# A change to a kernel

A Trainium2 kernel in raw Bass for eight cores. Each change is traced through the code before it is run; then its result is given, and at the end why.

## The inputs

From the reference program:

~~~python
kernel_name = 'mk_conv_seq_d1_conv_nchw256_4ce75c'
_drawn_inputs = setup_inputs
def setup_inputs(seed: int = 0):
    np.random.seed(seed)
    _w = jnp.asarray
    def _rec_inputs():
        import jax
        import jax.numpy as jnp
        _gk = jax.random.key(seed)
        x = -0.0002928 + 1 * jax.random.normal(jax.random.fold_in(_gk, 1), (4, 256, 64, 64), jnp.float32)
        return x
    x = _rec_inputs()
    def _L0_conv_setup():
        import jax, jax.numpy as jnp
        import numpy as np
        EPS = 1e-05
        key = jax.random.key(seed)
        ks = jax.random.split(key, 6)
        B, C, H, W = (4, 256, 64, 64)
        Cr = C // 4
        return {'x': jax.random.normal(ks[0], (B, C, H, W), dtype=jnp.float32), 'gamma': jax.random.normal(ks[1], (1,), dtype=jnp.float32), 'w1': jax.random.normal(ks[2], (Cr, C), dtype=jnp.float32) * 0.05, 'b1': jax.random.normal(ks[3], (Cr,), dtype=jnp.float32) * 0.05, 'w2': jax.random.normal(ks[4], (C, Cr), dtype=jnp.float32) * 0.05, 'b2': jax.random.normal(ks[5], (C,), dtype=jnp.float32) * 0.05}
    _L0_conv_all = _L0_conv_setup()
    _L0_conv_in = {k: v for k, v in _L0_conv_all.items() if k in ('gamma', 'w1', 'b1', 'w2', 'b2', )}
    del _L0_conv_all
    return {
        "x": x,
        "L0_conv_gamma": _L0_conv_in["gamma"],
        "L0_conv_w1": _L0_conv_in["w1"],
        "L0_conv_b1": _L0_conv_in["b1"],
        "L0_conv_w2": _L0_conv_in["w2"],
        "L0_conv_b2": _L0_conv_in["b2"],
    }
def setup_inputs(seed=0):
    import zlib
    import numpy as np
    out = dict(_drawn_inputs(seed))
    spreads = {}
    factors = {'L0_conv_w1': 3.122}
    for name, (base, spread) in spreads.items():
        noise = np.random.default_rng([zlib.crc32(name.encode()), seed]).standard_normal(out[name].shape)
        drawn = base * np.exp(spread * noise) if base else spread * noise
        out[name] = jnp.asarray(drawn.astype(out[name].dtype))
    for name, factor in factors.items():
        out[name] = (out[name] * factor).astype(out[name].dtype)
    return out
~~~

## The kernel

This version passes the check below. Parts that the changes do not touch are left out, as marked.

~~~python
import math
from collections import namedtuple
from contextlib import ExitStack
import numpy as np
import concourse.bass as bass
from concourse import mybir
F32 = mybir.dt.float32
F16 = mybir.dt.float16
I32 = mybir.dt.int32
ALU = mybir.AluOpType
ACT = mybir.ActivationFunctionType
AX = mybir.AxisListType
CORES = 8
P = 128
BLK = 512
TPB = BLK // P
RING = 4
# ... lines 18 to 21 left out
EPS = 1e-5
# ... lines 23 to 27 left out
Tile = namedtuple("Tile", "k kind row blk t v acc first last o kept taken pair bank before")
GROUP = 2
PAIR_TILES = 2
def block_order(NB):
    QB = NB // 2
    columns = [b for i in range(QB) for b in (i, QB + i)]
    return [columns[1], columns[0]] + columns[2:]
def tile_order(NB, NT, CH, slots):
    QB, QT = NB // 2, NT // 2
    tiles, accs = [], []
# ... lines 38 to 42 left out
    def add(kind, row, blk, t, pv=False, first=False, last=False, kept=(), taken=(), pair=None):
        nonlocal v, o
        other = kind == "other"
        k = len(tiles)
        bank = k % RING if own0 is None else (k - own0) % (RING - 1)
        tiles.append(Tile(k, kind, row, blk, t, v if pv else None, len(accs) if pv else None, first, last,
                          o if other else None, kept, taken, pair, bank, holds.get(bank)))
        holds[bank] = tiles[-1]
# ... lines 51 to 53 left out
    for g in range((NT - QT) // GROUP):
        for blk in columns if g else block_order(NB):
            inside = [c for c in range((blk - QB) * TPB, (blk - QB + 1) * TPB) if c >= 0]
            for t in range(GROUP):
                taken = tuple((c, unit[c, g]) for c in inside if c < g * GROUP)
                later = sorted({c // PAIR_TILES for c in inside if c >= (g + 1) * GROUP})
                kept = list(zip(later, sorted(free.pop() for _ in later)))
                unit.update({(g * GROUP + t, pair): slot for pair, slot in kept})
                add("other", QT + g * GROUP + t, blk, t, blk < QB, t == 0, t == GROUP - 1, kept=tuple(kept), taken=taken)
            if blk < QB:
                accs.append(blk)
            for c in inside:
                if c < g * GROUP:
# ... lines 67 to 72 left out
    for p in range(len(pairs) + 1):
        if p < len(pairs):
            i, j = pairs[p]
            for t in range(TPB):
                add("direct", i * TPB + t, j, t, True, t == 0, t == TPB - 1, pair=p)
            accs.append(j)
        if p >= 1:
            i, j = pairs[p - 1]
            for t in range(TPB):
                add("flip", j * TPB + t, i, t, True, t == 0, t == TPB - 1, pair=p - 1)
            accs.append(i)
    own0 = len(tiles)
    for i in range(QB):
        for t in range(TPB):
            add("direct", i * TPB + t, i, t, True, t == 0, t == TPB - 1)
        accs.append(i)
    return tiles, accs
def attention_gate_kernel(nc, xt, xq, gamma, w1t, b1, w2t, b2, out):
    NB, _, _, C = xt.shape
    N = NB * BLK
    NT = N // P
    QB, QT = NB // 2, NT // 2
    NQ = N // 2
    R = w1t.shape[1]
    CH = C // P
    assert CH == 2 and NB == 8 and GROUP == 2
    KEEP_SLOTS = 32
    KEEP_COLS = PAIR_TILES * P
    tiles, accs = tile_order(NB, NT, CH, KEEP_SLOTS)
    prepared = block_order(NB)
    place = {b: idx for idx, b in enumerate(prepared)}
    TILES = len(tiles)
    by_v = [tile for tile in tiles if tile.v is not None]
    others = [tile for tile in tiles if tile.o is not None]
    ends = {tile.k: tile for tile in by_v if tile.last}
    keeping = {tile.k: n for n, tile in enumerate(tile for tile in tiles if tile.kept)}
    OTHERS = len(others)
    PER_GROUP = GROUP * NB
# ... lines 111 to 115 left out
    BY_ACT = 3
# ... lines 117 to 120 left out
    for tile in by_v:
        if tile.v >= len(by_v) - Z_LATE:
            continue
        z_copy[tile.v] = tile.t % Z_COPIES
        z_prior[tile.v] = newest.get((tile.blk, z_copy[tile.v]))
        newest[tile.blk, z_copy[tile.v]] = tile.v
    def column(row):
        return place[row // TPB] * TPB + row % TPB
    with ExitStack() as ctx:
        def sb(name, shape, dt):
            return ctx.enter_context(nc.sbuf_tensor(name, shape, dt))
        def sem(name):
            return ctx.enter_context(nc.semaphore(name))
        xh = sb("xh", [P, NT, CH, P], F16)
        xl = sb("xl", [P, NT, CH, P], F16)
        xTh = sb("xTh", [P, NT, C], F16)
        xTl = sb("xTl", [P, NT, C], F16)
        store = sb("store", [P, EXP_SLOTS, BLK], F32)
        x_in = store[:, 0:NB * TPB * C // BLK, :].rearrange("p s n -> p (s n)").rearrange("p (i t c) -> p i t c", i=NB, t=TPB)
# ... lines 140 to 144 left out
        s_wide = weight[:, 0:QB * BLK // 2].bitcast(F16).rearrange("p (i t j) -> p i t j", i=QB, t=TPB)
        found = cacc[:].rearrange("p k n -> p (k n)").bitcast(F16).rearrange("p (t k j) -> p t k j", t=NT, k=CH)
        zsum = sb("zsum", [P, Z_COPIES, NQ], F32)
        shift = sb("shift", [P, NQ], F16)
        TURN_SLOTS = 3
        keep = sb("keep", [P, KEEP_SLOTS, KEEP_COLS], F32)
        xTn = keep[:, 0:TURN_SLOTS * TPB * C // KEEP_COLS, :].rearrange("p s n -> p (s n)").rearrange(
            "p (u t c) -> p u t c", u=TURN_SLOTS, t=TPB)
# ... lines 153 to 160 left out
        identh = sb("identh", [P, P], F16)
# ... lines 162 to 165 left out
        stats = sb("stats", [P, NT, 6], F32)
        mv = sb("mv", [P, NT, 2], F32)
        ve = sb("ve", [P, NT], F32)
        half = sb("half", [P, NT], F32)
        r0 = sb("r0", [P, NT], F32)
        r1 = sb("r1", [P, NT], F32)
        r2 = sb("r2", [P, NT], F32)
        r3 = sb("r3", [P, NT], F32)
        rs = sb("rs", [P, NT], F32)
        offset = sb("offset", [P, BY_ACT * TPB], F32)
        negm = sb("negm", [P, TPB], F32)
        d1 = sb("d1", [P, NT], F32)
        scol = sb("scol", [P, NT], F32)
        nbias = sb("nbias", [P, NT], F32)
        vmin = sb("vmin", [P, 1], F32)
        low = sb("low", [1, 1], F32)
        flag = sb("flag", [1, 1], I32)
        smax = sb("smax", [P, NB], F32)
        srow = sb("srow", [P, NT], F32)
        z_part = sb("z_part", [P, 2, GROUP, NB], F32)
        z_row = sb("z_row", [P, 2, GROUP], F32)
        rz_row = sb("rz_row", [P, 2, GROUP], F32)
# ... lines 188 to 190 left out
        w_pair = sb("w_pair", [P, NT, 2], F16)
# ... lines 192 to 209 left out
        ps = ctx.enter_context(nc.psum_tensor("ps", [P, 8, BLK], F32))
        ACC = RING
        SIDE = RING - 1
        SUM_BANK, MIN_BANK = 7, 6
        W_COL, H_COL, Z_COL = TPB, TPB + NT, TPB + NT + 1
        def side_bank(i):
            return SIDE if i < QB - 1 else 1
        def acc_bank(n):
            return ACC + CH * (n % 2)
        passed = sem("passed")
        x_ld = [sem(f"x_ld{i}") for i in range(NB)]
        par_in = sem("par_in")
        consts = sem("consts")
        par_done = sem("par_done")
        st_done = sem("st_done")
# ... lines 225 to 244 stand in the diff
        turned_ps = sem("turned_ps")
        wide_ps = sem("wide_ps")
        shift_across = [sem(f"shift_across{i}") for i in range(1, QB)]
        shift_done = sem("shift_done")
# ... lines 249 to 252 left out
        mx_s = sem("mx_s")
        mx_done = sem("mx_done")
        mx_chain = sem("mx_chain")
# ... lines 256 to 260 left out
        mx_free = sem("mx_free")
# ... lines 262 to 293 left out
        z_ps = sem("z_ps")
        ez_done = sem("ez_done")
        y_ld = [sem(f"y_ld{j}") for j in range(QB)]
        y_done = sem("y_done")
# ... lines 298 to 305 stand in the diff
            i = tile.o // GROUP + BY_ACT
# ... lines 307 to 314 stand in the diff
            return z_added[v % E_SLOTS], 16 * (v // E_SLOTS + 1)
        def wait_apart(eng, *waits):
            for s, value in waits:
                eng.wait_ge(s, value)
            eng.sem_inc(passed, 1)
        z_wide = e_ring[:, by_v[-1].v % E_SLOTS, :]
        def copies_by(tile):
            if tile.pair is not None:
                return len(keeping) + tile.pair * TPB + tile.t + 1
            return len(keeping) + PAIRS * TPB + tile.blk * (TPB - 1) + min(tile.t + 1, TPB - 1)
        def cols(blk):
            return slice(blk * BLK, (blk + 1) * BLK)
        def channels(x, k, row, n):
            return x[:, row:row + n, k, :]
        def wide(frm):
            return frm.rearrange("p (t j) -> p t j", j=P)
        @block.sync
        def _(sp):
            for i, b in enumerate(prepared):
                sp.dma_start(x_in[:, i], xt[b]).then_inc(x_ld[i], 16)
            sp.dma_start(w1T[:], w1t.rearrange("(k p) r -> p k r", p=P)).then_inc(par_in, 16)
            sp.dma_start(w2T[:], w2t).then_inc(par_in, 16)
            sp.dma_start(b1c[:], b1.rearrange("(r a) -> r a", a=1)).then_inc(par_in, 16)
# ... lines 338 to 353 stand in the diff
            for j in range(QB):
                sp.dma_start(y[:, j], xq[j]).then_inc(y_ld[j], 16)
            for j in range(QB):
                for k in range(CH):
                    wait_apart(sp, (y_done, j * CH + k + 1))
                    sp.dma_start(out[j][:, k], y[:, j, k]).then_inc(y_out, 16)
            sp.wait_ge(y_out, 16 * CH * QB)
        @block.gpsimd
        def _(pool):
            nc.gpsimd.memset(identf[:], 0.0).then_inc(consts, 1)
            nc.gpsimd.memset(half[:], -0.5).then_inc(consts, 1)
            nc.gpsimd.memset(ones[:], 1.0).then_inc(consts, 1)
            nc.gpsimd.memset(ones16[:], 1.0).then_inc(consts, 1)
            nc.gpsimd.memset(zones[:], float(2.0 ** -Z_DOWN)).then_inc(consts, 1)
            nc.gpsimd.memset(zones16[:], float(2.0 ** -Z_DOWN)).then_inc(consts, 1)
# ... lines 369 to 400 stand in the diff
                wait_apart(pool, (e_done, v + 1), prior)
# ... lines 402 to 430 stand in the diff
                                                scale=rs[:, n:n + 1])
                last.then_inc(norm_act, 1)
# ... lines 433 to 445 stand in the diff
                act.wait_ge(xs_ps, 1)
# ... lines 447 to 466 stand in the diff
                pair, slot = tile.kept[0]
                n = len(tile.kept)
                a = (pair * PAIR_TILES % TPB) * P
                step = tile.kept[1][1] - slot if n > 1 else 1
                to = keep[:, slot:slot + step * (n - 1) + 1:step, :]
                frm = ps[:, tile.bank, a:a + n * KEEP_COLS].rearrange("p (s n) -> p s n", s=n)
                nc.scalar.copy(to, frm).then_inc(copy_done, 1)
            def row_exps(tile):
# ... lines 475 to 480 left out
                elif tile.o < PER_GROUP:
                    act.wait_ge(*normalised(tile.o // 2))
                if g >= 2 and tile.o % PER_GROUP == 0:
                    act.wait_ge(zrow_done, g - 1)
                n = column(tile.row)
                nc.scalar.activation(store[:, tile.o % EXP_SLOTS, :], ps[:, tile.bank, :], ACT.Exp,
                                     bias=nbias[:, n:n + 1], scale=float(2.0 ** (-2 * XS)),
                                     accum_out=z_part[:, g % 2, tile.t, tile.blk:tile.blk + 1]).then_inc(row_exp, 1)
            def keep_scores(tile):
                act.wait_ge(s_ready, tile.k + 1)
                act.wait_ge(sub_done, tile.v + 1)
                if tile.pair is not None:
                    nc.scalar.copy(s_mem[:, tile.pair % 2, tile.t, :], ps[:, tile.bank, :]).then_inc(copy_done, 1)
                elif tile.t < TPB - 1:
                    later = slice((tile.t + 1) * P, BLK)
                    nc.scalar.copy(s_mem[:, tile.blk % 2, tile.t, later], ps[:, tile.bank, later]).then_inc(copy_done, 1)
# ... lines 497 to 502 left out
                    act.wait_ge(el_done, v - E_SLOTS + 1)
                    act.wait_ge(*added(v - E_SLOTS))
                nc.scalar.activation(e_ring[:, v % E_SLOTS, :], t_ring[:, v % EXPONENTS, :], ACT.Exp).then_inc(e_done, 1)
            def high_weight(j):
# ... lines 507 to 515 stand in the diff
                    exps(tile.v)
                if tile.kind == "other":
                    row_exps(tile)
# ... lines 519 to 525 stand in the diff
                if 0 <= tile.k - (OWN0 - 2 * NB) < NB:
                    high_weight(tile.k - (OWN0 - 2 * NB))
                if tile.k == OWN0 + 2:
                    act.wait_ge(wcol_ps, 1)
                    nc.scalar.copy(w_pair[:, :, 0], ps[:, SIDE, W_COL:W_COL + NT]).then_inc(wh_done, 1)
            act.wait_ge(zb_done, QB)
            act.wait_ge(el_done, by_v[-1].v + 1)
            nc.scalar.copy(z_wide, ps[:, side_bank(QB - 1), :]).then_inc(zw_done, 1)
# ... lines 534 to 541 left out
        def _(dve):
            count = [0]
            def chained(ins):
# ... lines 545 to 551 left out
                last.then_inc(st_done, 1)
            def variances(i):
                dve.wait_ge(st_done, i + 1)
# ... lines 555 to 564 stand in the diff
                dve.wait_ge(ve_done, n + 1)
                chained(nc.vector.tensor_tensor(r1[:, s], r0[:, s], r0[:, s], ALU.mult))
                chained(nc.vector.tensor_tensor(r2[:, s], r1[:, s], ve[:, s], ALU.mult))
                chained(nc.vector.tensor_scalar(r3[:, s], r2[:, s], -0.5 * 2 ** XS, 1.5 * 2 ** XS, ALU.mult, ALU.add))
                chained(nc.vector.tensor_tensor(rs[:, s], r3[:, s], r0[:, s], ALU.mult))
            def tokens(to, i):
                for t in range(TPB):
                    n = i * TPB + t
                    last = nc.vector.tensor_scalar(to[:, t, :], x_in[:, i, t, :], mv[:, n, 0:1], rs[:, n:n + 1],
# ... lines 574 to 602 stand in the diff
            chained(nc.vector.reciprocal(d1[:], ve[:]))
            nc.vector.tensor_scalar(nbias[:], d1[:], C * EPS, ES * math.log(2.0) - C, ALU.mult, ALU.add)
            nc.vector.tensor_scalar(scol[:], d1[:], -C * EPS, C - ES * math.log(2.0), ALU.mult, ALU.add)
            dve.wait_ge(vminT, 1)
            nc.vector.tensor_reduce(low[:], ps[0:1, MIN_BANK, 0:P], AX.X, ALU.min).then_inc(fchain, 1)
            dve.wait_ge(fchain, 1)
            nc.vector.tensor_scalar(flag[:], low[:], VAR_SAFE, None, ALU.is_lt).then_inc(flag_done, 1)
            wait_apart(dve, (flag_done, 1))
            search = dve.alloc_register("search_dve")
# ... lines 612 to 624 stand in the diff
                        dve.wait_ge(mx_turn, i)
                        dve.wait_ge(mx_xh, i)
                    tokens(searched, i).then_inc(mx_norm, 1)
# ... lines 628 to 653 stand in the diff
                nc.vector.tensor_copy(s_wide[:, i], scol[:, n:n + TPB].unsqueeze(2).broadcast_to([P, TPB, P])
                                      ).then_inc(wide_done, 1)
            def sub(tile):
                dve.wait_ge(s_ready, tile.k + 1)
                if tile.o is not None and tile.o < PER_GROUP and tile.t == 0:
                    dve.wait_ge(*((shift_across[tile.blk - 1], 16) if tile.blk else (shift_done, 1)))
                if tile.v >= EXPONENTS:
                    dve.wait_ge(e_done, tile.v - EXPONENTS + 1)
                nc.vector.scalar_tensor_tensor(t_ring[:, tile.v % EXPONENTS, :], ps[:, tile.bank, :], float(2.0 ** (-2 * XS)),
                                               shift[:, cols(tile.blk)], ALU.mult, ALU.subtract).then_inc(sub_done, 1)
            def low_part(v):
# ... lines 665 to 667 left out
                nc.vector.tensor_tensor(el_ring[:, v % RING, :], e_ring[:, v % E_SLOTS, :], eh_ring[:, v % RING, :],
                                        ALU.subtract).then_inc(el_done, 1)
            def add_context(tile):
                n, bank = tile.acc, acc_bank(tile.acc)
                dve.wait_ge(pv_done, tile.v + 1)
                to = cacc[:, :, cols(tile.blk)]
                if n < QB:
                    nc.vector.tensor_copy(to, ps[:, bank:bank + CH, :]).then_inc(acc_done, 1)
                else:
                    dve.wait_ge(acc_done, n)
                    nc.vector.tensor_tensor(to, to, ps[:, bank:bank + CH, :], ALU.add).then_inc(acc_done, 1)
            def row_sums(g):
                dve.wait_ge(row_exp, (g + 1) * PER_GROUP)
                nc.vector.tensor_reduce(z_row[:, g % 2, :], z_part[:, g % 2], AX.X, ALU.add).then_inc(zrow_done, 1)
# ... lines 682 to 684 left out
            def add_weight(tile):
                g = tile.o // PER_GROUP
                to = weight[:, cols(tile.blk)]
# ... lines 688 to 690 left out
                if g == 0 and tile.t == 0:
                    nc.vector.tensor_scalar(to, frm, rz_row[:, 0, 0:1], None, ALU.mult).then_inc(w_done, 1)
                else:
                    nc.vector.scalar_tensor_tensor(to, frm, rz_row[:, g % 2, tile.t:tile.t + 1], to, ALU.mult, ALU.add
                                                   ).then_inc(w_done, 1)
            def whole_sums(i):
                for s in range(Z_COPIES):
                    dve.wait_ge(*added(newest[i, s]))
                nc.vector.tensor_tensor(zsum[:, 0, cols(i)], zsum[:, 0, cols(i)], zsum[:, 1, cols(i)], ALU.add
                                        ).then_inc(zt_done, 1)
            def own_sums(i):
# ... lines 702 to 704 left out
                nc.vector.tensor_scalar(rz_pair[:, 0, :], rz[:], float(2.0 ** (ZS - Z_DOWN)), None, ALU.mult).then_inc(rchain, 1)
                dve.wait_ge(rchain, 3 * i + 2)
                nc.vector.scalar_tensor_tensor(rz_pair[:, 1, :], rz[:], float(2.0 ** (ZS - Z_DOWN)), rz_pair[:, 0, :],
                                               ALU.mult, ALU.subtract).then_inc(rchain, 1)
# ... lines 709 to 714 left out
            def normalise_context(i):
# ... lines 716 to 723 left out
                for k in range(CH):
                    to = cacc[:, k, cols(i)]
                    nc.vector.scalar_tensor_tensor(to, to, float(2.0 ** -(XS + ZS)), by, ALU.mult, ALU.mult,
                                                   accum_out=csum[:, k, i:i + 1]).then_inc(cn_done, 1)
            def last_context():
                dve.wait_ge(pv_done, by_v[-1].v + 1)
                for k in range(CH):
                    nc.vector.scalar_tensor_tensor(t_ring[:, k, :], ps[:, acc_bank(len(accs) - 1) + k, :], float(2.0 ** -(XS + ZS)),
                                                   z_wide, ALU.mult, ALU.mult,
                                                   accum_out=csum[:, k, QB:QB + 1]).then_inc(cn_done, 1)
            def low_weight(j):
# ... lines 735 to 743 stand in the diff
                if tile is not None and tile.v is not None:
                    sub(tile)
                after = k - LAG - OWN0
# ... lines 747 to 750 left out
                if waiting is not None:
                    low_part(waiting)
                waiting = tile.v if tile is not None else None
# ... lines 754 to 763 stand in the diff
                w = k - PAIR0 + OTHERS if tile is None or tile.o is None else tile.o
                if 0 <= w - W_LAG < OTHERS:
                    add_weight(others[w - W_LAG])
                if w % PER_GROUP == 0 and 1 <= w // PER_GROUP <= GROUPS:
                    row_sums(w // PER_GROUP - 1)
                if 0 <= k - 1 - (OWN0 - 2 * NB) < NB:
                    low_weight(k - 1 - (OWN0 - 2 * NB))
                if k == OWN0 + 3:
                    dve.wait_ge(wh_done, 1)
                    nc.vector.tensor_tensor(w_pair[:, :, 1], ps[:, SIDE, W_COL:W_COL + NT], w_pair[:, :, 0], ALU.subtract
                                            ).then_inc(wp_done, 1)
                if k == OWN0 + TPB + CH:
                    dve.wait_ge(o_ps, 1)
                    nc.vector.tensor_reduce(osum[:], ps[:, SIDE, 0:2 * CH].rearrange("p (k a) -> p k a", k=CH),
                                            AX.X, ALU.add).then_inc(gchain, 1)
# ... lines 779 to 781 left out
                    nc.vector.scalar_tensor_tensor(base[:], osum[:], float(2.0 ** -XS), xsum[:], ALU.mult, ALU.add
# ... lines 783 to 791 left out
            nc.vector.tensor_reduce(ctot[:], csum[:, :, 0:QB], AX.X, ALU.add).then_inc(gchain, 1)
            dve.wait_ge(gchain, 3)
            nc.vector.tensor_tensor(pool_in[:], ctot[:], base[:], ALU.add).then_inc(pin_done, 1)
            last_context()
            dve.wait_ge(cn_done, (QB + 1) * CH)
            to = cacc[:, :, cols(QB - 1)]
            nc.vector.tensor_tensor(to, to, t_ring[:], ALU.add).then_inc(cn_last, 1)
            dve.wait_ge(ez_done, CH)
            nc.vector.tensor_scalar(ez1[:], ez[:], 1.0, None, ALU.add).then_inc(gchain, 1)
# ... lines 801 to 804 left out
            nc.vector.tensor_scalar(gcw[:], cw[:], gam[:], None, ALU.mult).then_inc(gchain, 1)
            dve.wait_ge(gchain, 6)
            for j in range(QB):
# ... lines 808 to 810 left out
                for k in range(CH):
                    nc.vector.scalar_tensor_tensor(y[:, j, k, :], cacc[:, k, cols(j)], gcw[:, k:k + 1], y[:, j, k, :],
                                                   ALU.mult, ALU.add).then_inc(y_done, 1)
        @block.tensor
        def _(pe):
            def sums_x(i):
                pe.wait_ge(x_ld[i], 16)
                for t in range(0, TPB, CH):
                    last = nc.tensor.matmul(ps[0:1, SUM_BANK, :], ones[:], x_in[:, i, t:t + CH, :].rearrange("p t c -> p (t c)"),
                                            start=(i == 0 and t == 0), stop=(i == NB - 1 and t == TPB - CH))
# ... lines 821 to 829 stand in the diff
                before = tile.before
                if before is None:
                    return
                if before.kind == "other":
                    pe.wait_ge(row_exp, before.o + 1)
                if before.kept:
                    pe.wait_ge(copy_done, keeping[before.k] + 1)
                if before.kind == "direct":
# ... lines 838 to 866 stand in the diff
                    kept = [keep[:, unit, :] for _, unit in tile.taken]
                    copies = sum(1 for at in keeping if at < tile.k - tile.o % PER_GROUP)
                else:
                    kept = [s_mem[:, tile.blk % 2, u, :] for u in range(tile.t if tile.pair is None else 0)]
                    copies = copies_by(tile) - (tile.t < TPB - 1)
                new = len(kept) * P
                if new < BLK:
                    for k in range(CH):
                        for a, c in ((xh, xh), (xh, xl), (xl, xh)):
                            last = nc.tensor.matmul(wide(ps[:, slot, new:]), a[:, tile.row, k, :],
                                                    channels(c, k, tile.blk * TPB + len(kept), TPB - len(kept)),
                                                    start=(k == 0 and a is xh and c is xh), stop=(k == CH - 1 and a is xl))
                if kept:
                    pe.wait_ge(copy_done, copies)
                for i, scored in enumerate(kept):
                    last = nc.tensor.transpose(ps[:, slot, i * P:(i + 1) * P], scored[:, tile.t * P:(tile.t + 1) * P], identf[:])
                last.then_inc(s_ready, 1)
# ... lines 884 to 890 left out
            def context(tile):
                bank = acc_bank(tile.acc)
                pe.wait_ge(el_done, tile.v + 1)
# ... lines 894 to 905 stand in the diff
                                                start=(tile.first and a is xTh and c is eh_ring),
                                                stop=(tile.last and c is el_ring))
                last.then_inc(pv_done, 1)
# ... lines 909 to 928 left out
            def spread_sums(i):
                pe.wait_ge(rz_done, i + 1)
                for t in range(TPB):
                    for a in range(2):
                        last = nc.tensor.matmul(ps[:, side_bank(i), t * P:(t + 1) * P], rz_wide[:, a, t, :], identh[:],
                                                start=(a == 0), stop=(a == 1))
                last.then_inc(zb_done, 1)
            def weight_columns():
                pe.wait_ge(wl_cast, NB)
                pe.wait_ge(sub_done, tiles[OWN0 - 1].v + 1)
                for t in range(NT):
# ... lines 940 to 943 left out
            def other_sums(k, part):
                pe.wait_ge(wp_done, 1)
                o = 2 * k
                for t in range(part * QT, (part + 1) * QT):
                    nc.tensor.matmul(ps[:, SIDE, o:o + 2], xTh[:, t, k * P:(k + 1) * P], w_pair[:, t, :],
                                     start=(t == 0), stop=False)
                    nc.tensor.matmul(ps[:, SIDE, o:o + 1], xTl[:, t, k * P:(k + 1) * P], w_pair[:, t, 0:1],
                                     start=False, stop=(t == NT - 1))
            def token_sums():
                for k in range(CH):
                    for t in range(CH):
                        last = nc.tensor.matmul(ps[:, SIDE, 2 * CH + k:2 * CH + k + 1], x_row[0:1, t, k * P:(k + 1) * P],
                                                ones[0:1, :], start=(t == 0), stop=(t == CH - 1))
# ... lines 957 to 980 stand in the diff
                    for k in range(CH):
                        for t in range(TPB):
                            last = nc.tensor.transpose(ps[:, ACC + k, t * P:(t + 1) * P], searched[:, t, k * P:(k + 1) * P],
                                                       identf[:])
                    last.then_inc(mx_turn, 1)
                with pe.Fori(0, NT) as r:
                    for u in range(QB):
                        pe.wait_ge(mx_free, 1)
                        pe.sem_inc(mx_free, -1)
                        for j in range(2):
                            for k in range(CH):
# ... lines 992 to 1001 stand in the diff
                    if tiles[k].kind == "flip":
                        flipped(tiles[k])
                    else:
                        scores(tiles[k])
# ... lines 1006 to 1010 left out
                done = tiles[k - LAG] if k >= LAG else None
# ... lines 1012 to 1039 left out
def kernel(x, L0_conv_gamma, L0_conv_w1, L0_conv_b1, L0_conv_w2, L0_conv_b2):
# ... lines 1041 to 1043 left out
    B, C, H, W = x.shape
    N = H * W
    NB, QB, CH = N // BLK, N // BLK // 2, C // P
# ... lines 1047 to 1054 left out
    for core in range(CORES):
        b, h = divmod(core, CORES // B)
        tokens = np.roll(x[b].reshape(C, N), -h * (N // 2), axis=1)
        xt = np.ascontiguousarray(tokens.reshape(C, NB, TPB, P).transpose(1, 3, 2, 0))
# ... lines 1059 to 1069 left out
~~~

## The check

Each version is built for the chip and then run in the instruction-level simulator with its race detector on. The run must end, and the outputs must be finite and agree with the reference within bounds. A version can fail by a data race, a semaphore race, a deadlock, NaN or inf, wrong values, a read of memory that it has not written, or a refusal by the build. The simulator fills memory that was never written with NaN and refuses most reads of bytes that still belong to an earlier tile. The race detector takes semaphore waits and drains, with what follows from them, as order. Queue order serves between TensorE's matmuls and transposes, except in the row-tile case below; on another engine it does not order a compute instruction's write after an earlier compute instruction's read, whatever the distance. It also counts as data races, when nothing orders them, two engines on one PSUM bank and 32-partition quadrant, reads included; two matmuls from different row tiles of one tiling mode into one bank and quadrant; and two Pool instructions in which different Q7 cores both read or both write the same 16 partitions, the cores being counted from each operand's start partition. A wait on an engine's compute instruction covers its earlier compute instructions. Most reads of SBUF or PSUM bytes last written under another tensor's name are refused, padding included.

## Change 1, to the kernel above

~~~diff
--- before.py
+++ after.py
@@ -225,20 +225,17 @@
         ag_done = sem("ag_done")
         ve_done = sem("ve_done")
         pow_done = sem("pow_done")
-        rs_done = sem("rs_done")
         rs_pool = sem("rs_pool")
         pchain = sem("pchain")
         norm_act = sem("norm_act")
         norm_done = sem("norm_done")
-        xTh_act = sem("xTh_act")
-        xTh_pool = sem("xTh_pool")
+        xTh_done = sem("xTh_done")
         xTl_done = sem("xTl_done")
         xs_ps = sem("xs_ps")
         xsum_done = sem("xsum_done")
         xrow_done = sem("xrow_done")
-        xh_done = sem("xh_done")
         xl_done = sem("xl_done")
-        xh_across = [sem(f"xh_across{i}") for i in range(2, NB)]
+        xh_across = [sem(f"xh_across{i}") for i in range(NB)]
         xl_across = [sem(f"xl_across{i}") for i in range(2, NB)]
         dchain = sem("dchain")
         wide_done = sem("wide_done")
@@ -298,8 +295,8 @@
         cn_last = sem("cn_last")
         y_out = sem("y_out")
         block = ctx.enter_context(nc.Block())
-        CHUNKS = [0, 1, 2, 4, 6, 8]
-        ACT_CASTS = BY_ACT + 1
+        CHUNKS = [0, 1, 2, 3, 5, 8]
+        POOL_ROOTS = 3
         def prepares(tile):
             if tile.o is None or tile.o >= PER_GROUP or tile.t != GROUP - 1:
                 return 0
@@ -307,8 +304,6 @@
             return i if BY_ACT < i < NB else 0
         def normalised(i):
             return (norm_act, i + 1) if i < BY_ACT else (norm_done, i - BY_ACT + 1)
-        def cast(i):
-            return (xTh_act, i + 1) if i < ACT_CASTS else (xTh_pool, i - ACT_CASTS + 1)
         def chunk(n):
             return slice(CHUNKS[n] * TPB, CHUNKS[n + 1] * TPB)
         def added(v):
@@ -338,16 +333,18 @@
             with nc.allow_non_contiguous_dma(reason="a few hundred bytes"):
                 sp.dma_start(b2c[:], b2.rearrange("(k p) -> p k", p=P)).then_inc(par_in, 16)
             sp.dma_start(gam[:], gamma.rearrange("(a g) -> a g", a=1).broadcast_to([P, 1])).then_inc(par_in, 16)
-            for i in range(2, NB):
+            for i in range(NB):
                 n = prepared[i] * TPB
-                wait_apart(sp, cast(i))
+                wait_apart(sp, (xTh_done, i + 1))
                 sp.dma_start_transpose(xh[:, n:n + TPB].rearrange("p t k j -> p (t k) j"),
-                                       xTh[:, n:n + TPB, :].rearrange("p t c -> p (t c)")).then_inc(xh_across[i - 2], 16)
+                                       xTh[:, n:n + TPB, :].rearrange("p t c -> p (t c)")).then_inc(xh_across[i], 16)
+                if i < 2:
+                    continue
                 if i - 1 < QB:
                     wait_apart(sp, (wide_done, i))
                     sp.dma_start_transpose(shift[:, cols(i - 1)].rearrange("p (t j) -> p t j", t=TPB),
                                            s_wide[:, i - 1].rearrange("p t j -> p (t j)")).then_inc(shift_across[i - 2], 16)
-                wait_apart(sp, (xTl_done, i + 1))
+                wait_apart(sp, (xTl_done, TPB * (i + 1)))
                 sp.dma_start_transpose(xl[:, n:n + TPB].rearrange("p t k j -> p (t k) j"),
                                        xTl[:, n:n + TPB, :].rearrange("p t c -> p (t c)")).then_inc(xl_across[i - 2], 16)
             wait_apart(sp, (w_done, OTHERS))
@@ -369,32 +366,35 @@
             pool.wait_ge(consts, 6)
             nc.gpsimd.affine_select(out=identf[:], in_=identf[:], compare_op=ALU.not_equal, fill=1.0, base=0,
                                     pattern=[[-1, P]], channel_multiplier=1).then_inc(consts, 1)
+            def guarded(n):
+                pool.wait_ge(ag_done, CHUNKS[n + 1])
+                s = chunk(n)
+                nc.gpsimd.tensor_scalar(ve[:, s], mv[:, s, 1], EPS, None, ALU.add).then_inc(ve_done, 1)
             def power(n):
                 pool.wait_ge(ve_done, n + 1)
                 s = chunk(n)
                 nc.gpsimd.tensor_tensor(r0[:, s], ve[:, s], half[:, s], ALU.pow).then_inc(pow_done, 1)
             def roots(n):
-                s, one = chunk(n), slice(CHUNKS[n] * TPB, (CHUNKS[n] + 1) * TPB)
+                s, first = chunk(n), 5 * n
+                if n:
+                    pool.wait_ge(rs_pool, n)
                 pool.wait_ge(pow_done, n + 1)
                 nc.gpsimd.tensor_tensor(r1[:, s], r0[:, s], r0[:, s], ALU.mult).then_inc(pchain, 1)
-                nc.gpsimd.tensor_scalar(negm[:], mv[:, one, 0], -1.0, None, ALU.mult).then_inc(pchain, 1)
-                pool.wait_ge(pchain, 1)
+                nc.gpsimd.tensor_scalar(negm[:], mv[:, s, 0], -1.0, None, ALU.mult).then_inc(pchain, 1)
+                pool.wait_ge(pchain, first + 1)
                 nc.gpsimd.tensor_tensor(r2[:, s], r1[:, s], ve[:, s], ALU.mult).then_inc(pchain, 1)
-                pool.wait_ge(pchain, 3)
+                pool.wait_ge(pchain, first + 3)
                 nc.gpsimd.tensor_scalar(r3[:, s], r2[:, s], -0.5 * 2 ** XS, 1.5 * 2 ** XS, ALU.mult, ALU.add).then_inc(pchain, 1)
-                pool.wait_ge(pchain, 4)
+                pool.wait_ge(pchain, first + 4)
                 nc.gpsimd.tensor_tensor(rs[:, s], r3[:, s], r0[:, s], ALU.mult).then_inc(pchain, 1)
-                pool.wait_ge(pchain, 5)
-                nc.gpsimd.tensor_tensor(offset[:, one], negm[:], rs[:, one], ALU.mult).then_inc(rs_pool, 1)
-            def high_transposed(i):
-                wait_apart(pool, normalised(i))
-                n = prepared[i] * TPB
-                nc.gpsimd.tensor_copy(xTh[:, n:n + TPB, :], xTn[:, i % TURN_SLOTS]).then_inc(xTh_pool, 1)
-            def low_transposed(i):
-                wait_apart(pool, cast(i))
-                n = prepared[i] * TPB
-                nc.gpsimd.tensor_tensor(xTl[:, n:n + TPB, :], xTn[:, i % TURN_SLOTS], xTh[:, n:n + TPB, :], ALU.subtract
-                                        ).then_inc(xTl_done, 1)
+                pool.wait_ge(pchain, first + 5)
+                nc.gpsimd.tensor_tensor(offset[:, s], negm[:], rs[:, s], ALU.mult).then_inc(rs_pool, 1)
+            def low_transposed(i, tiles=range(TPB)):
+                wait_apart(pool, (xTh_done, i + 1))
+                for t in tiles:
+                    n = prepared[i] * TPB + t
+                    nc.gpsimd.tensor_tensor(xTl[:, n, :], xTn[:, i % TURN_SLOTS, t, :], xTh[:, n, :], ALU.subtract
+                                            ).then_inc(xTl_done, 1)
             def add_sums(tile):
                 v = tile.v
                 prior = (z_zero, 1) if z_prior[v] is None else added(z_prior[v])
@@ -402,29 +402,29 @@
                 nc.gpsimd.dma_start(zsum[:, z_copy[v], cols(tile.blk)], e_ring[:, v % E_SLOTS, :], accum_op=ALU.add
                                     ).then_inc(z_added[v % E_SLOTS], 16)
             nc.gpsimd.memset(zsum[:], 0.0).then_inc(z_zero, 1)
-            power(0)
-            power(1)
+            for n in range(POOL_ROOTS):
+                guarded(n)
+                power(n)
+                roots(n)
             low_transposed(0)
-            power(2)
-            roots(2)
-            low_transposed(1)
+            guarded(3)
             power(3)
+            low_transposed(1, range(0, 2))
+            guarded(4)
+            low_transposed(1, range(2, TPB))
             low_transposed(2)
             power(4)
-            low_transposed(3)
             for tile in tiles:
                 if tile.v in z_copy:
                     add_sums(tile)
                 if prepares(tile):
-                    if prepares(tile) >= ACT_CASTS:
-                        high_transposed(prepares(tile))
                     low_transposed(prepares(tile))
         @block.scalar
         def _(act):
             act.wait_ge(consts, 7)
             nc.scalar.copy(identh[:], identf[:]).then_inc(par_done, 1)
             def normalise(i):
-                act.wait_ge(*((rs_done, i + 1) if i < 2 else (rs_pool, 1)))
+                act.wait_ge(rs_pool, i + 1)
                 for t in range(TPB):
                     n = i * TPB + t
                     last = nc.scalar.activation(xTn[:, i, t, :], x_in[:, i, t, :], ACT.Identity, bias=offset[:, n:n + 1],
@@ -433,13 +433,9 @@
             def high_transposed(i):
                 act.wait_ge(*normalised(i))
                 n = prepared[i] * TPB
-                nc.scalar.copy(xTh[:, n:n + TPB, :], xTn[:, i % TURN_SLOTS]).then_inc(xTh_act, 1)
-            def high(i):
-                act.wait_ge(turned_ps, 2 * i + 1)
-                for k in range(CH):
-                    nc.scalar.copy(channels(xh, k, prepared[i] * TPB, TPB), wide(ps[:, ACC + k, :])).then_inc(xh_done, 1)
+                nc.scalar.copy(xTh[:, n:n + TPB, :], xTn[:, i % TURN_SLOTS]).then_inc(xTh_done, 1)
             def low(i):
-                act.wait_ge(turned_ps, 2 * i + 2)
+                act.wait_ge(turned_ps, i + 1)
                 for k in range(CH):
                     nc.scalar.copy(channels(xl, k, prepared[i] * TPB, TPB), wide(ps[:, ACC + k, :])).then_inc(xl_done, 1)
             def row_of_x():
@@ -447,20 +443,20 @@
                 nc.scalar.copy(x_row[:], ps[0:1, SUM_BANK, :].rearrange("p (t c) -> p t c", t=CH)).then_inc(xrow_done, 1)
             normalise(0)
             high_transposed(0)
-            high(0)
             normalise(1)
             high_transposed(1)
+            normalise(2)
             low(0)
-            high(1)
-            normalise(2)
             high_transposed(2)
-            low(1)
             act.wait_ge(par_in, 16 * 5)
             nc.scalar.mul(nb2[:], b2c[:], -1.0).then_inc(par_done, 1)
+            low(1)
+            act.wait_ge(wide_ps, 1)
+            nc.scalar.copy(shift[:, cols(0)], ps[:, MIN_BANK, :]).then_inc(shift_done, 1)
             act.wait_ge(shifts_final, 1)
             def keep_rows(tile):
                 if tile.o == PER_GROUP:
-                    act.wait_ge(xTl_done, NB)
+                    act.wait_ge(xTl_done, TPB * NB)
                 if not tile.kept:
                     return
                 act.wait_ge(s_ready, tile.k + 1)
@@ -507,9 +503,6 @@
                 act.wait_ge(w_done, OTHERS)
                 nc.scalar.copy(wh[:, cols(j)], weight[:, cols(j)]).then_inc(wh_cast, 1)
             for tile in tiles:
-                if tile.k == 1:
-                    act.wait_ge(wide_ps, 1)
-                    nc.scalar.copy(shift[:, cols(0)], ps[:, ACC, :]).then_inc(shift_done, 1)
                 if tile.kind == "direct":
                     keep_scores(tile)
                 if tile.v is not None:
@@ -519,7 +512,7 @@
                     keep_rows(tile)
                     if tile.o == 1:
                         high_transposed(BY_ACT)
-                    if BY_ACT < prepares(tile) < ACT_CASTS:
+                    if prepares(tile):
                         high_transposed(prepares(tile))
                     if tile.o == PER_GROUP // 2 - 1:
                         row_of_x()
@@ -555,10 +548,6 @@
                 for t in range(i * TPB, (i + 1) * TPB):
                     last = nc.vector.bn_aggr(mv[:, t, :], stats[:, t, :])
                 last.then_inc(ag_done, 1)
-            def guarded(n):
-                dve.wait_ge(ag_done, CHUNKS[n + 1])
-                s = chunk(n)
-                nc.vector.tensor_scalar(ve[:, s], mv[:, s, 1], EPS, None, ALU.add).then_inc(ve_done, 1)
             def inverse_roots(n, chained):
                 s = chunk(n)
                 dve.wait_ge(pow_done, n + 1)
@@ -574,29 +563,12 @@
                                                    ALU.subtract, ALU.mult)
                 return last
             def normalise(i):
-                dve.wait_ge(xTl_done, i - TURN_SLOTS + 1)
+                dve.wait_ge(xTl_done, TPB * (i - TURN_SLOTS + 1))
                 tokens(xTn[:, i % TURN_SLOTS], i).then_inc(norm_done, 1)
             dve.wait_ge(consts, 7)
-            def scales(n):
-                inverse_roots(n, chained)
-                s = chunk(n)
-                nc.vector.scalar_tensor_tensor(offset[:, s], mv[:, s, 0], -1.0, rs[:, s], ALU.mult, ALU.mult
-                                               ).then_inc(rs_done, 1)
             for i in range(NB):
                 statistics(i)
-                if i < 2:
-                    variances(i)
-                    guarded(i)
-                    if i == 0:
-                        scales(0)
-                    continue
-                if i == 2:
-                    scales(1)
-                    continue
-                if i % 2:
-                    variances(i - 1)
-                    variances(i)
-                    guarded((i + 1) // 2)
+                variances(i)
             dve.wait_ge(ag_done, NB)
             nc.vector.tensor_reduce(vmin[:], mv[:, :, 1], AX.X, ALU.min).then_inc(vmin_done, 1)
             dve.wait_ge(ve_done, len(CHUNKS) - 1)
@@ -612,13 +584,13 @@
             dve.reg_load(search, flag[0:1, 0:1])
             with dve.If_ne(search, 0):
                 dve.wait_ge(dchain, count[0])
-                dve.wait_ge(rs_pool, 1)
+                dve.wait_ge(rs_pool, POOL_ROOTS)
                 again = [0]
                 def chained_here(ins):
                     again[0] += 1
                     ins.then_inc(mx_roots, 1)
                     dve.wait_ge(mx_roots, again[0])
-                for n in range(3, len(CHUNKS) - 1):
+                for n in range(POOL_ROOTS, len(CHUNKS) - 1):
                     inverse_roots(n, chained_here)
                 for i in range(NB):
                     if i:
@@ -628,26 +600,27 @@
                     dve.wait_ge(mx_norm, i + 1)
                     dve.sem_inc(mx_tokens, 1)
                     dve.wait_ge(mx_turn, i + 1)
-                    n = prepared[i] * TPB
-                    nc.vector.tensor_copy(found[:, n:n + TPB], ps[:, ACC:ACC + CH, :].rearrange("p k (t j) -> p t k j", j=P)
+                    nc.vector.tensor_copy(found[:, i * TPB:(i + 1) * TPB], ps[:, ACC:ACC + CH, :].rearrange("p k (t j) -> p t k j", j=P)
                                           ).then_inc(mx_xh, 1)
                 dve.wait_ge(mx_xh, NB)
                 dve.sem_inc(mx_free, 1)
-                for r in range(NT):
-                    n = column(r)
+                with dve.Fori(0, NT) as r:
                     for u in range(QB):
-                        dve.wait_ge(mx_s, QB * r + u + 1)
+                        dve.wait_ge(mx_s, 1)
+                        dve.sem_inc(mx_s, -1)
                         nc.vector.tensor_reduce(smax[:, u * 2:(u + 1) * 2], ps[:, ACC:ACC + 2, :], AX.X, ALU.max
                                                 ).then_inc(mx_done, 1)
-                        dve.wait_ge(mx_done, QB * r + u + 1)
+                        dve.wait_ge(mx_done, 1)
+                        dve.sem_inc(mx_done, -1)
                         dve.sem_inc(mx_free, 1)
-                    nc.vector.tensor_reduce(srow[:, n:n + 1], smax[:], AX.X, ALU.max).then_inc(mx_chain, 1)
-                    dve.wait_ge(mx_chain, r + 1)
+                    nc.vector.tensor_reduce(srow[:, bass.ds(r, 1)], smax[:], AX.X, ALU.max).then_inc(mx_chain, 1)
+                    dve.wait_ge(mx_chain, 1)
+                    dve.sem_inc(mx_chain, -1)
                 nc.vector.tensor_scalar(nbias[:], srow[:], -2.0 ** (-2 * XS), ES * math.log(2.0), ALU.mult, ALU.add
                                         ).then_inc(mx_chain, 1)
                 nc.vector.tensor_scalar(scol[:], srow[:], 2.0 ** (-2 * XS), -ES * math.log(2.0), ALU.mult, ALU.add
                                         ).then_inc(mx_chain, 1)
-                dve.wait_ge(mx_chain, NT + 2)
+                dve.wait_ge(mx_chain, 2)
             dve.sem_inc(shifts_final, 1)
             def widen(i):
                 n = place[i] * TPB
@@ -735,9 +708,9 @@
                 dve.wait_ge(wh_cast, j + 1)
                 nc.vector.tensor_tensor(wl[:, cols(j)], weight[:, cols(j)], wh[:, cols(j)], ALU.subtract).then_inc(wl_cast, 1)
             widen(0)
-            dve.wait_ge(rs_pool, 1)
+            widen(1)
+            inverse_roots(POOL_ROOTS, chained)
             normalise(BY_ACT)
-            widen(1)
             waiting = None
             for k in range(TILES + LAG + 2):
                 tile = tiles[k] if k < TILES else None
@@ -754,10 +727,9 @@
                 if k - LAG - 1 in ends and ends[k - LAG - 1] is not by_v[-1]:
                     add_context(ends[k - LAG - 1])
                 if k == GROUP:
-                    inverse_roots(3, chained)
                     widen(2)
                 if k == 2 * GROUP:
-                    inverse_roots(4, chained)
+                    inverse_roots(POOL_ROOTS + 1, chained)
                     widen(3)
                 if tile is not None and prepares(tile):
                     normalise(prepares(tile))
@@ -821,9 +793,8 @@
                 return last
             def turned_shifts():
                 pe.wait_ge(wide_done, 1)
-                pe.wait_ge(xl_done, CH * 2)
                 for t in range(TPB):
-                    last = nc.tensor.matmul(ps[:, ACC, t * P:(t + 1) * P], s_wide[:, 0, t, :], identh[:],
+                    last = nc.tensor.matmul(ps[:, MIN_BANK, t * P:(t + 1) * P], s_wide[:, 0, t, :], identh[:],
                                             start=True, stop=True)
                 last.then_inc(wide_ps, 1)
             def free_bank(tile):
@@ -838,29 +809,22 @@
                     pe.wait_ge(copy_done, copies_by(before))
                 if before.v is not None:
                     pe.wait_ge(sub_done, before.v + 1)
-            def turned(x, i):
+            def turned_low(i):
+                pe.wait_ge(xTl_done, TPB * (i + 1))
+                if i:
+                    pe.wait_ge(xl_done, CH * i)
                 for k in range(CH):
                     for t in range(TPB):
-                        last = nc.tensor.matmul(ps[:, ACC + k, t * P:(t + 1) * P], x[:, prepared[i] * TPB + t, k * P:(k + 1) * P],
+                        last = nc.tensor.matmul(ps[:, ACC + k, t * P:(t + 1) * P], xTl[:, prepared[i] * TPB + t, k * P:(k + 1) * P],
                                                 identh[:], start=True, stop=True)
                 last.then_inc(turned_ps, 1)
-            def turned_high(i):
-                pe.wait_ge(*cast(i))
-                if i:
-                    pe.wait_ge(xl_done, CH * i)
-                turned(xTh, i)
-            def turned_low(i):
-                pe.wait_ge(xTl_done, i + 1)
-                pe.wait_ge(xh_done, CH * (i + 1))
-                turned(xTl, i)
             def scores(tile):
                 free_bank(tile)
                 if tile.o is not None and tile.o < PER_GROUP and tile.t == 0:
+                    pe.wait_ge(xh_across[place[tile.blk]], 16)
                     if place[tile.blk] < 2:
-                        pe.wait_ge(xh_done, CH * (place[tile.blk] + 1))
                         pe.wait_ge(xl_done, CH * (place[tile.blk] + 1))
                     else:
-                        pe.wait_ge(xh_across[place[tile.blk] - 2], 16)
                         pe.wait_ge(xl_across[place[tile.blk] - 2], 16)
                 slot = tile.bank
                 if tile.kind == "other":
@@ -894,12 +858,12 @@
                 if tile.first and tile.acc >= 2:
                     pe.wait_ge(acc_done, tile.acc - 1)
                 if tile.v == 0:
-                    pe.wait_ge(xTl_done, 1)
+                    pe.wait_ge(xTl_done, TPB)
                     pe.wait_ge(shift_done, 1)
                 if tile.first and tile.acc == 1:
                     pe.wait_ge(xrow_done, 1)
                 if tile.o == 2 * PER_GROUP:
-                    pe.wait_ge(xTl_done, NB)
+                    pe.wait_ge(xTl_done, TPB * NB)
                 for k in range(CH):
                     for a, c in ((xTh, eh_ring), (xTl, eh_ring), (xTh, el_ring)):
                         last = nc.tensor.matmul(ps[:, bank + k, :], a[:, tile.row, k * P:(k + 1) * P], c[:, tile.v % RING, :],
@@ -957,24 +921,18 @@
                 last.then_inc(o_ps, 1)
             pe.wait_ge(consts, 7)
             pe.wait_ge(par_done, 1)
-            for i in range(3):
+            for i in range(NB - 2):
                 sums_x(i)
-            turned_high(0)
-            sums_x(3)
             turned_low(0)
-            sums_x(4)
-            turned_high(1)
-            scores(tiles[0])
-            scores(tiles[1])
-            sums_x(5)
+            sums_x(NB - 2)
             pe.wait_ge(vmin_done, 1)
             nc.tensor.matmul(ps[0:1, MIN_BANK, 0:P], vmin[:], identf[:], start=True, stop=True).then_inc(vminT, 1)
-            turned_low(1)
+            scores(tiles[0])
             wait_apart(pe, (flag_done, 1))
             search = pe.alloc_register("search_pe")
             pe.reg_load(search, flag[0:1, 0:1])
             with pe.If_ne(search, 0):
-                pe.wait_ge(xl_done, CH * 2)
+                pe.wait_ge(xl_done, CH)
                 with pe.Fori(0, NB):
                     pe.wait_ge(mx_tokens, 1)
                     pe.sem_inc(mx_tokens, -1)
@@ -992,10 +950,11 @@
                                 last = nc.tensor.matmul(wide(ps[:, ACC + j, :]), found[:, bass.ds(r, 1), k, :],
                                                         channels(found, k, (u * 2 + j) * TPB, TPB), start=(k == 0), stop=(k == CH - 1))
                         last.then_inc(mx_s, 1)
+                pe.wait_ge(mx_free, 1)
+            turned_low(1)
+            scores(tiles[1])
             turned_shifts()
             for k in range(GROUP, TILES + LAG):
-                if k == 3 * GROUP:
-                    sums_x(NB - 2)
                 if k == 3 * GROUP + 1:
                     sums_x(NB - 1).then_inc(xs_ps, 1)
                 if k < TILES:
~~~

### Trace

1. The diff, in order.
 - Semaphores: `rs_done`, `xTh_act`, `xTh_pool` and `xh_done` go. `xTh_done` arrives, and `xh_across` covers all 8 blocks.
 - `CHUNKS` becomes `[0, 1, 2, 3, 5, 8]`, `ACT_CASTS` goes, `POOL_ROOTS = 3` arrives, and `cast` goes.
 - SP transposes `xh` for every block and waits `xTl_done` in units of TPB.
 - Pool gains `guarded`, `roots` for chunks 0 to 2 and a per-tile `low_transposed`. It loses `high_transposed`, and its call list changes.
 - ACT does every `xTh` cast, loses `high`, and copies the shift from `MIN_BANK` before its loop.
 - DVE loses `guarded` and `scales`. Its search becomes a `Fori`, and `inverse_roots` covers chunks 3 and 4.
 - PE loses `turned_high`, moves `turned_shifts` to bank 6, changes its waits and reorders its prologue.

2. Pool roots. Chunks 0, 1 and 2 are one block of 4 columns each, so `negm` `[P, 4]` matches `mv[:, s, 0]`, and `offset` `[P, 12]` holds columns 0 to 11. Each `roots` call adds 5 to `pchain`: n=0 waits 1, 3, 4, 5; n=1 waits 6, 8, 9, 10; n=2 waits 11, 13, 14, 15. Is `negm` overwritten while the previous offset still reads it? `pool.wait_ge(rs_pool, n)` precedes the new writes, and that semaphore is raised by the offset instruction. Closed.

3. Variances and powers. DVE raises `ag_done` once per block. Pool's `guarded` waits 1, 2, 3, 5, 8, and `ve_done` ends at 5, which is DVE's `dve.wait_ge(ve_done, len(CHUNKS) - 1)`. Can Pool be held before `guarded(4)` by something that needs DVE's flag? Before it stand `low_transposed(0)` (`xTh_done` 1) and half of `low_transposed(1)` (`xTh_done` 2). ACT casts blocks 0 and 1 before its first `low`, needing only `rs_pool` 1 and 2. No cycle.

4. ACT and PE prologue. ACT `low(0)` waits `turned_ps` 1. PE issues `turned_low(0)` after `sums_x(0..5)` and `xTl_done` 4, which Pool's first call gives. `scores(tiles[0])` waits `xh_across[0]` and `xl_done` 2. Both come from blocks already prepared. After the branch, `turned_low(1)` waits `xTl_done` 8 and `xl_done` 2, and ACT `low(1)` then waits `turned_ps` 2. `turned_shifts` waits `wide_done` 1 from `widen(0)`, which follows `shifts_final`. ACT then copies bank 6 and raises `shift_done`. The chain advances.

5. Bank 6. It first holds the variance minimum, which DVE reads before raising `flag_done`. PE waits `flag_done` before `turned_shifts`, so the write follows the read. Accumulator 1 later uses banks 6 and 7, after `pe.wait_ge(shift_done, 1)` at v=0, so the copy is finished. Banks 4 and 5 are last read by `low(1)`, earlier on ACT than the shift copy, and the stated wait rule covers it. Closed.

6. Search branch. `mx_free` receives 1 + QB·NT increments. PE consumes QB·NT and waits for the last one. `mx_s`, `mx_done` and `mx_chain` are each taken down by one after each wait, `mx_s` and `mx_done` QB times per trip and `mx_chain` once, and the final `mx_chain` wait is 2 after two increments. `found` is now in prepared order, matching `srow[:, bass.ds(r, 1)]`, since the columns of `rs` are in prepared order too. Nothing wrong is visible.

7. Which blocks get a low part? `low_transposed(i, tiles=range(TPB))` is the only writer of `xTl` and the only incrementer of `xTl_done`. The explicit calls are now `low_transposed(0)`, the two halves of block 1, and `low_transposed(2)`. The diff removes `low_transposed(3)`. Does the loop supply block 3 instead? `prepares` uses `i = tile.o // GROUP + BY_ACT` and `return i if BY_ACT < i < NB else 0`, only where `tile.t == 1`. By hand: o=1 gives 0+3=3, and 3<3 is false, so 0; o=3 gives 4; o=5 gives 5; o=7 gives 6; o=9 gives 7; o=11 gives 8, so 0. Block 3 is absent. ACT has its special case, `if tile.o == 1: high_transposed(BY_ACT)`, and DVE has `normalise(BY_ACT)`, but Pool has no counterpart.

8. Consequence for the bytes. `prepared` is `[4, 0, 1, 5, 2, 6, 3, 7]`, so position 3 is block 5, and `n = 20`: `xTl[:, 20:24, :]` is never written. `xTl` is its own `sb` tensor, with no other printed writer.

9. Is that region read, or does everything stop first? SP at i=3 waits `(xTh_done, 4)`, given by ACT at o=1, then `(wide_done, 3)`, given by `widen(2)` at k=2. It then waits `(xTl_done, TPB * (i + 1))` = 16. Blocks 0 to 2 give 12. The next Pool call is `low_transposed(4)` at tile o=3. DVE's `normalise(4)` at k=3 waits `xTl_done` 8, already given. ACT then casts block 4 (`xTh_done` 5) at o=3. Pool first does `add_sums` for v=0 and v=1 (tiles 2 and 3, block 0), whose exponentials are made on ACT at those tiles. Tiles 2 and 3 need only positions 0 and 1. So Pool adds 4 and the count reaches 16 by block 4's increments. SP's wait passes, and its DMA transpose reads `xTl[:, 20:24]`, unwritten. This is reached on every schedule, since nothing ahead needs a later block.

10. What follows. The simulator's NaN would go into `xl` rows 20 to 23, then into the scores of tiles 6 and 7. Separately, the total of `xTl_done` is 7·4 = 28, while SP at i=7, ACT's `keep_rows` at o=16 and PE at o=32 wait for `TPB * NB` = 32. A hang is therefore also certain, but later: SP's wait at i=7 follows its read at i=3.

11. Remaining places. DVE's `normalise(6)` waits 16 and reuses `xTn` slot 0 of block 3. ACT's cast of block 3 is covered because block 4's low part waited `xTh_done` 5. `inverse_roots(4)` waits `pow_done` 5, given by `power(4)` ahead of Pool's loop, and runs at k=4 before `normalise(5)` at k=5. These close.

12. Ranking. The transpose of never-written `xTl` rows at SP's fourth block is met first. NaN in the scores comes next, and the unreachable 32 after that. If the simulator lets the read and the NaN go by, the run ends as a hang. The forecast is a failure, first by the read of unwritten memory, with the hang as the main alternative.

Verdict before the run: it reads memory that it has not written, or goes out of bounds (chance of passing: 3 in 100).

### Result

The version read memory that it had not written, or went out of bounds.

~~~text
RuntimeError: Attempt to read data for sbuf tensor xTl (id: 9) accessed memory that's uninitialized
~~~

## Trying a fix

Steps 7 to 9 found this fault: the message's `xTl` is unwritten in rows 20 to 23, block 5 at prepared position 3. Pool must supply `low_transposed(3)`; placing it after `power(4)` keeps prepared order, so the count 16 means block 3.

~~~diff
--- before.py
+++ after.py
@@ -415,4 +415,5 @@
             low_transposed(2)
             power(4)
+            low_transposed(3)
             for tile in tiles:
                 if tile.v in z_copy:
~~~

The call writes the four missing rows and brings `xTl_done` to 32, so both the unwritten read and the later hang close. Its new wait is `xTh_done` 4, raised by ACT at o=1; tiles 0 and 1 have no `v` and need no later Pool work, and `power(4)` already precedes it. The search branch is therefore not held either. The remaining risk is a race in the reordered prologue that the first error hid. Chance of passing: 87 in 100.

The patched version passed the check.

The run confirms that the added call closes the unwritten read and that nothing behind it stops the kernel in this check; the patched version was not run on a chip. The patch cures the fault. It gives up no part of the change: Pool holds back its loop until ACT has cast position 3 at o=1, as the version before the change also did by its own call. No other printed place needs mending.

## Why change 1 failed

The deciding rule, refusal of a read of unwritten bytes, comes from the check; the missing write comes from the code. A wait for at least a count does not tell which block raised it. Before the change, the call ahead of Pool's loop wrote position 3 in prepared order, so the count SP waited for meant that block.

A chip would be harmed too (not run): with the total short of `TPB * NB`, SP would wait for ever at i=7. It would then never raise `xl_across[5]`, so PE would wait for ever in `scores` at the block in position 7, before the waits for 32 in `keep_rows` and `context` come into play.

The trace in hindsight. The forecast was right, and by the true cause. Step 7 decided it by evaluating `prepares` at o=1, and step 9 showed how position 4 (called block 4 there) fills SP's count.

The result settles that the run gets as far as reading unwritten `xTl`; the message does not name the reader, so SP's transpose at i=3 is the likely one. The later hang named in step 10 was not seen in a run. The patched version passed with the call restored, which brings the total to the 32 that those waits ask for. Step 5's claim on banks 6 and 7 rests partly on left-out lines.

To carry over. When per-block calls are moved between engines or regrouped, list by hand which block each remaining call and loop guard covers; a cumulative semaphore can be met by a later block's increments while an earlier block was never written.
